# A change to a kernel

A Trainium2 kernel in raw Bass. Each change is traced through the code before it is run; then its result is given, and at the end why.

## The inputs

From the reference program:

~~~python
kernel_name = 'mk_conv_attn_hybrid_d4_conv_nchw512_r4_acbb0f'
~~~

The reference program's inputs, by name, type and shape:

~~~text
x: float32 [16, 128, 16, 16]
L0_conv_conv_w: float32 [32, 128, 1, 1]
L0_conv_conv_b: float32 [32]
L0_conv_conv_k_w: float32 [1, 2, 1, 1]
L0_conv_conv_k_b: float32 [1]
L0_conv_conv_k2_w: float32 [1, 2, 1, 1]
L0_conv_conv_k2_b: float32 [1]
L0_conv_conv_kernel_w: float32 [25, 1, 1, 1]
L0_conv_conv_kernel_b: float32 [25]
L0_conv_conv_kernel2_w: float32 [9, 1, 1, 1]
L0_conv_conv_kernel2_b: float32 [9]
L0_conv_adap_bias: float32 [32]
L0_conv_atrous_bias: float32 [32]
L0_conv_fuse_w: float32 [128, 64, 1, 1]
L0_conv_fuse_b: float32 [128]
L2_attn_Wq: float32 [128, 128]
L2_attn_bq: float32 [128]
L2_attn_Wk: float32 [128, 128]
L2_attn_bk: float32 [128]
L2_attn_Wv: float32 [128, 128]
L2_attn_bv: float32 [128]
L2_attn_Wo: float32 [128, 128]
L2_attn_bo: float32 [128]
L2_ffn_router_w: float32 [8, 128]
L2_ffn_w_gate: float32 [8, 128, 256]
L2_ffn_w_up: float32 [8, 128, 256]
L2_ffn_w_down: float32 [8, 256, 128]
L3_attn_Wq: float32 [128, 128]
L3_attn_Wkv: float32 [256, 128]
L3_ffn_Wg: float32 [128, 8]
L3_ffn_W: float32 [8, 128, 512]
L3_ffn_V: float32 [8, 128, 512]
L3_ffn_W2: float32 [8, 512, 128]
~~~

## The kernel

This version passes the check below. Parts that the changes do not touch are left out, as marked.

~~~python
from contextlib import ExitStack
import concourse.bass as bass
from concourse import mybir
F32 = mybir.dt.float32
F32R = mybir.dt.float32r
U32 = mybir.dt.uint32
I32 = mybir.dt.int32
ALU = mybir.AluOpType
ACT = mybir.ActivationFunctionType
AX_X = mybir.AxisListType.X
P = 128
N, C, H, W = 16, 128, 16, 16
PIX = H * W
TOK = N * PIX
TILES = TOK // P
GN_GROUP = C // 32
CM = 32
# ... lines 18 to 29 left out
    def __init__(self, eng, sem, base=0):
        self.eng, self.sem, self.n = eng, sem, base
# ... lines 32 to 39 left out
    def sb(self, name, shape, dt=F32):
        return self.ctx.enter_context(self.nc.sbuf_tensor(name, shape, dt))
    def sem(self, name):
        s = self.ctx.enter_context(self.nc.semaphore(name))
        Kit.used.append(s)
        return s
# ... lines 46 to 65 left out
def pipeline(eng, stages, items, width=4):
# ... lines 67 to 69 left out
    def step(at, known=None):
        for lag, body in stages:
            item = None if known is None else known - lag
            if item is None or 0 <= item < items:
                body(at + -lag, item == 0, item == items - 1)
# ... lines 75 to 97 left out
def adaptive_conv(nc, top, x_dram, cw_dram, cb_dram, f1_dram, f2_dram, fuse_dram, ab_dram, fb_dram,
                  taps_dram, scal_dram):
    X, ps = top.X, top.ps
    with ExitStack() as ctx:
# ... lines 102 to 131 left out
        w_in, taps_in = k.sem("w_in"), k.sem("taps_in")
# ... lines 133 to 135 left out
        std_ready, xn_ready = k.sem("std_ready"), k.sem("xn_ready")
# ... lines 137 to 170 left out
        def _(act):
# ... lines 172 to 175 left out
            def normed(pair):
                for a in range(2):
                    n = 2 * pair + a
                    last = nc.scalar.activation(xn[:, bass.ds(n * PIX, PIX)], X[:, bass.ds(n * PIX, PIX)], ACT.Identity,
                                                bias=shift[:, bass.ds(n, 1)], scale=top.rstd[:, bass.ds(n, 1)])
                last.then_inc(xn_ready, 1)
            def features(pair, b):
                act.wait_ge(feat_ps, pair + 1)
                src = ps[:, b, :].rearrange("p (n r c) -> p n r c", n=2, c=W)
                for q in range(QUADS):
                    rows = slice(q * CM, (q + 1) * CM)
# ... lines 187 to 190 left out
            def lone_taps(pair):
                for a in range(2):
                    n = 2 * pair + a
                    act.wait_ge(wimg_used, n + 1)
                    for t in LONE:
                        last = nc.scalar.activation(wimg[:, a, t, :], f1[:], ACT.Copy,
                                                    scale=gk[:, 0, bass.ds(n, 1), t])
# ... lines 198 to 212 left out
        def _(pe):
# ... lines 214 to 218 left out
            pe.wait_ge(w_in, 7 * 16)
# ... lines 220 to 223 left out
            def features(pair, b):
                pe.wait_ge(xn_ready, pair + 1)
# ... lines 226 to 254 left out
        def _(dve):
# ... lines 256 to 259 left out
            for q in range(QUADS):
                for t in range(TAP_TILES):
                    (row, col), real = tap_of(t, q)
                    rows = slice(q * CM, (q + 1) * CM)
# ... lines 264 to 283 left out
            nc.vector.scalar_tensor_tensor(shift[:], top.mean[:], -1.0, top.rstd[:], ALU.mult,
                                           ALU.mult).then_inc(shift_ready, 1)
            nc.vector.tensor_tensor(pooled[:], pooled[:], top.rstd[:], ALU.mult).then_inc(pooled_ready, 1)
            dve.wait_ge(g_ps, 1)
            dve.wait_ge(w_in, 7 * 16)
# ... lines 289 to 291 left out
            for m in range(2):
# ... lines 293 to 302 left out
                nc.vector.scalar_tensor_tensor(gk[:, m, :, :], kimg[:], 0.0, each(counts[:, m, :]), ALU.max,
                                               ALU.mult).then_inc(gk_ready, 1)
# ... lines 305 to 341 left out
def box_conv(nc, top, load_next):
    X, T, ps = top.X, top.T, top.ps
    PH, PW = H + 2, W + 2
    with ExitStack() as ctx:
# ... lines 346 to 351 left out
        rows = k.sb("rows", [P, 4, PH * W])
# ... lines 353 to 357 left out
        pad_ready, rows_half, rows_ready, mid_ready, tok_ps, tok_ready = (
            k.sem(s) for s in ("pad_rd", "rows_half", "rows_rd", "mid_rd", "tok_ps", "tok_rd"))
        MEAN, VAR = ps[:, 4, 0:N], ps[:, 4, N:2 * N]
        image = lambda n: X[:, bass.ds(n * PIX, PIX)]
# ... lines 362 to 366 left out
        def _(act):
            act.wait_ge(var_ps, 1)
            nc.scalar.activation(top.rstd[:], VAR, ACT.Sqrt, bias=top.eps5[:]).then_inc(std_ready, 1)
            act.wait_ge(norm_ready, 1)
            act.sem_inc(tok_ready, 4)
            def normed(at, first, last):
                act.wait_ge(rows_ready, at.n + 1)
                inner = pad[:, at.b4, :].rearrange("p (r c) -> p r c", c=PW)[:, 1:1 + H, 1:1 + W]
                nc.scalar.activation(inner, image(at.n).rearrange("p (r c) -> p r c", c=W), ACT.Identity,
                                     bias=shift[:, bass.ds(at.n, 1)],
                                     scale=top.rstd[:, bass.ds(at.n, 1)]).then_inc(pad_ready, 1)
            def tokens(at, first, last):
                act.wait_ge(tok_ps, at.n + 5)
                nc.scalar.activation(T[:, bass.ds(2 * at.n, 2), :].rearrange("p t c -> p (t c)"),
                                     ps[:, at.b4, 0:2 * P], ACT.Copy).then_inc(tok_ready, 1)
# ... lines 382 to 392 left out
        def _(pe):
# ... lines 394 to 398 left out
            def transpose(at, first, last):
                pe.wait_ge(mid_ready, at.n + 1)
                pe.wait_ge(tok_ready, at.n + 1)
                for half in range(2):
                    o = ps[:, at.b4, half * P:(half + 1) * P]
                    row = half * P
                    nc.tensor.matmul(o, rows[:, at.b4, row:row + P], top.ident[:], start=True, stop=False)
                    nc.tensor.matmul(o, rows[:, at.b4, row + 2 * W:row + 2 * W + P], top.ident[:], start=False,
                                     stop=False)
                    ins = nc.tensor.matmul(o, mid[:, at.b4, row:row + P], top.ident[:], start=False, stop=True)
                ins.then_inc(tok_ps, 1)
            pipeline(pe, [(0, transpose)], N)
        @block.vector
        def _(dve):
# ... lines 413 to 416 left out
            step(variances(nc, step, stats, dev[:], sq[:], PIX))
            dve.wait_ge(mean_ps, 1)
            step(nc.vector.tensor_copy(top.mean[:], MEAN))
            step(nc.vector.tensor_tensor(dev[:], mean_c[:], top.mean[:], ALU.subtract))
            step(nc.vector.tensor_tensor(dev[:], dev[:], dev[:], ALU.mult))
# ... lines 422 to 424 left out
            nc.vector.scalar_tensor_tensor(shift[:], top.mean[:], -1.0, top.rstd[:], ALU.mult,
                                           ALU.mult).then_inc(norm_ready, 1)
            def row_sums(at, first, last):
# ... lines 428 to 430 left out
                o = rows[:, at.b4, :].rearrange("p (r c) -> p r c", c=W)
# ... lines 432 to 434 left out
            def statistics(at, first, last):
                dve.wait_ge(tok_ready, at.n + 5)
                token_statistics(nc, top, at.n)
            pipeline(dve, [(0, row_sums), (3, statistics)], N)
def keep_warm(nc, top, products, bank, rhs=None):
    rhs = top.T[:].rearrange("p t c -> p (t c)") if rhs is None else rhs
    for _ in range(products):
        nc.tensor.matmul(top.ps[:, bank, :], top.ident[:], rhs[:, 0:512], start=True, stop=True)
def prepare_norm(nc, top, block, k, tag):
    chain, var_ready, std_ready, norm_ready = (
        k.sem(f"{tag}_{s}") for s in ("ln_chain", "ln_var_rd", "ln_std_rd", "ln_rd"))
    tmp = k.sb(f"{tag}_ln_tmp", [P, TILES])
    def on_vector(dve):
        step = Chain(dve, chain)
# ... lines 449 to 453 left out
    def on_scalar(act):
        act.wait_ge(var_ready, 1)
        nc.scalar.activation(top.ln_rstd[:], top.ln_rstd[:], ACT.Sqrt, bias=top.eps5[:]).then_inc(std_ready, 1)
    return on_vector, on_scalar
def wait_apart(eng, sem, value, passed):
    eng.wait_ge(sem, value)
    eng.sem_inc(passed, 1)
def image_loop(eng, body):
    body(0, 0, True, False)
    with eng.Fori(0, (N - 2) // 2) as i:
        for b in (1, 2):
            body(2 * i + b, b % 2, False, False)
    body(N - 1, (N - 1) % 2, False, True)
class AttentionWeights:
    def __init__(self, k):
        self.wq = k.sb("wq", [P, 2, P])
        self.wk = k.sb("wk", [P, 2, P])
        self.wv = k.sb("wv", [P, P])
        self.wo = k.sb("wo", [P, P])
        self.bq = k.sb("bq", [P, 2])
        self.bk = k.sb("bk", [P, 2])
        self.bv = k.sb("bv", [P, 1])
        self.bo = k.sb("bo", [P, 2, P])
        self.loaded = k.sem("attention_weights_in")
    def load(self, sp, wq, wk, wv, wo, bq, bk, bv, bo):
        for dst, src in ((self.wq, wq), (self.wk, wk)):
            sp.dma_start(dst[:].rearrange("p g c -> p (g c)"), src).then_inc(self.loaded, 16)
        for dst, src in ((self.wv, wv), (self.wo, wo), (self.bq, bq), (self.bk, bk), (self.bv, bv)):
            sp.dma_start(dst[:], src).then_inc(self.loaded, 16)
        for t in range(2):
            sp.dma_start(self.bo[:, t, :], bo.partition_broadcast(P)).then_inc(self.loaded, 16)
def softmax_attention(nc, top, weights):
    T, ps, ident = top.T, top.ps, top.ident
    NH, HD = 8, 16
# ... lines 488 to 493 stand in the diff
        bq, bk, bv, bo = weights.bq, weights.bk, weights.bv, weights.bo
        w_in = weights.loaded
        upper = k.sb("upper", [P, 1])
# ... lines 497 to 512 stand in the diff
        prob = k.sb("prob", [P, NH, 2, PIX])
        heads_T = k.sb("heads_T", [P, 2, PIX])
# ... lines 515 to 543 stand in the diff
            pool.wait_ge(chain2, 1)
# ... lines 545 to 558 stand in the diff
            nc.scalar.activation(warm[:], top.eps5[:], ACT.Exp)
            act.wait_ge(w_in, 9 * 16)
            act.wait_ge(masks_ready, 1)
            act.wait_ge(zeros_ready, 2)
            def transposed(m, b):
                act.wait_ge(xT_ps, m + 1)
                nc.scalar.activation(xT[:, b, :], XT, ACT.Copy).then_inc(xT_ready, 1)
# ... lines 566 to 627 stand in the diff
            pe.wait_ge(w_in, 9 * 16)
            def transpose(m, b, first=False):
                pe.wait_ge(xn_ready, m + 1)
                if not first:
                    pe.wait_ge(v_ready, m)
# ... lines 633 to 699 stand in the diff
                last.then_inc(heads_ps, 1)
            def heads_to_channels(n):
                pe.wait_ge(heads_ready, n + 1)
                for t in range(2):
                    last = nc.tensor.transpose(ATT[:, t * P:(t + 1) * P], heads[:, t, :], ident[:])
                last.then_inc(att_ps, 1)
            def output(n):
                pe.wait_ge(att_ready, n + 1)
                for t in range(2):
# ... lines 709 to 759 stand in the diff
        def _(dve):
            step = Chain(dve, chain)
# ... lines 762 to 808 stand in the diff
                                        inv[:].unsqueeze(2).broadcast_to([P, 2 * NH, HD]),
                                        ALU.mult).then_inc(heads_ready, 1)
            def add_output(n):
                dve.wait_ge(out_ps, n + 1)
# ... lines 813 to 843 stand in the diff
        last = nc.vector.bn_stats(top.ln_stats[:, bass.ds(t, 1), :].rearrange("p a s -> p (a s)"),
                                  top.T[:, bass.ds(t, 1), :].rearrange("p a c -> p (a c)"))
    return last
class Moe:
    E, TOP = 8, 2
    SLOT_TILES = (TOP * TOK + E * (P - 1)) // P
    def __init__(self, nc, k, hidden, tag):
        self.F = hidden
        self.tag = tag
        self.split = 2 * hidden > 512
        if self.split:
            self.w_high, self.w_low = (k.sb(f"{tag}_{s}", [P, self.E, 2 * hidden], F32R) for s in ("w_high", "w_low"))
        else:
            self.w_in = k.sb(f"{tag}_w_in", [P, self.E, 2 * hidden])
        self.w_out = k.sb(f"{tag}_w_out", [P, self.E, hidden // P, C])
        self.gather = k.sb(f"{tag}_gather", [P, self.SLOT_TILES], U32)
        self.scatter = k.sb(f"{tag}_scatter", [P, self.SLOT_TILES], U32)
        self.expert = k.sb(f"{tag}_expert", [P, self.SLOT_TILES], I32)
        self.weight = k.sb(f"{tag}_weight", [P, self.TOP, TILES])
        self.weights_in = k.sem(f"{tag}_weights_in")
        self.xn_dram = nc.dram_tensor(f"{tag}_normed", [TOK, C], F32, kind="Internal").ap()
        self.y_dram = nc.dram_tensor(f"{tag}_results", [TOK * self.TOP, C], F32, kind="Internal").ap()
class WeightSplit:
# ... lines 867 to 872 left out
    def piece(self, w, at):
        return w[:, bass.ds(at.round, 1), at.b * self.moe.F:(at.b + 1) * self.moe.F].rearrange("p e f -> p (e f)")
    def load(self, sp):
        sp.sem_inc(self.low_ready, 2)
        def body(at, first, last):
            sp.wait_ge(self.low_ready, at.n + 1)
            sp.dma_start(self.raw[:, at.b, :], self.piece(self.dram, at)).then_inc(self.loaded[at.b], 16)
        pipeline(sp, [(0, body)], N, 2)
    def high(self, act):
        def body(at, first, last):
            act.wait_ge(self.loaded[at.b], 16 * (at.round + 1))
            self.nc.scalar.activation(self.piece(self.moe.w_high, at), self.raw[:, at.b, :],
                                      ACT.Copy).then_inc(self.high_ready, 1)
        return body
    def low(self, pool):
        def body(at, first, last):
            pool.wait_ge(self.high_ready, at.n + 1)
            self.nc.gpsimd.tensor_tensor(self.piece(self.moe.w_low, at), self.raw[:, at.b, :],
                                         self.piece(self.moe.w_high, at), ALU.subtract).then_inc(self.low_ready, 1)
        return body
def linear_attention(nc, top, wq_dram, wkv_dram, moe, w_in_dram):
    T, ps, ident = top.T, top.ps, top.ident
    NH, HD = 8, 16
    EPS = 1e-6
    AW = C + NH
    with ExitStack() as ctx:
# ... lines 899 to 903 left out
        xT = k.sb("e_xT", [P, 2, PIX])
        q_exp = k.sb("e_q_exp", [P, PIX])
        q_pos = k.sb("e_q_pos", [P, PIX])
        q = k.sb("e_q", [P, 2, PIX])
# ... lines 908 to 912 left out
        inv = k.sb("e_inv", [P, 2, NH])
        heads = k.sb("e_heads", [P, 2, 2, C])
        w_in, chain, chain_pool, own_ready, ones_ready = (
            k.sem(f"e_{s}") for s in ("w_in", "chain", "chain_pool", "own_rd", "ones_rd"))
        xn_ready, xT_ps, xT_ready, q_ps, kv_ps, q_parts, kv_parts, qf_ready, kf_ready = (
            k.sem(f"e_{s}") for s in ("xn_rd", "xT_ps", "xT_rd", "q_ps", "kv_ps", "q_parts", "kv_parts",
                                      "qf_rd", "kf_rd"))
        sum_ps, sum_ready, out_ps, inv_ready, heads_ready, tok_ready = (
            k.sem(f"e_{s}") for s in ("sum_ps", "sum_rd", "out_ps", "inv_rd", "heads_rd", "tok_rd"))
        XT = lambda b: ps[:, 4 * b, 0:PIX]
        Q = lambda b: ps[:, 4 * b, PIX:2 * PIX]
        KV = lambda b: ps[:, 4 * b + 1, :].rearrange("p (t w c) -> p t w c", t=2, w=2)
        SUM = lambda b: ps[:, 4 * b + 2, 0:C + 1]
        OUT = lambda b: ps[:, 4 * b + 3, 0:2 * AW].rearrange("p (t c) -> p t c", t=2)
        block = ctx.enter_context(nc.Block())
        norm_on_vector, norm_on_scalar = prepare_norm(nc, top, block, k, "e")
        split = WeightSplit(nc, k, moe, w_in_dram)
        @block.sync
        def _(sp):
            sp.dma_start(wq[:], wq_dram).then_inc(w_in, 16)
            sp.dma_start(wkv[:], wkv_dram).then_inc(w_in, 16)
            split.load(sp)
        @block.gpsimd
        def _(pool):
# ... lines 937 to 945 left out
            pool.sem_inc(tok_ready, 2)
            def add_output(at, first, last):
                pool.wait_ge(heads_ready, at.n + 3)
                t = T[:, bass.ds(2 * at.n, 2), :]
                nc.gpsimd.tensor_tensor(t, t, heads[:, at.b], ALU.add).then_inc(tok_ready, 1)
            pipeline(pool, [(0, add_output), (0, split.low(pool))], N, 2)
        @block.scalar
        def _(act):
# ... lines 954 to 957 left out
            def transposed(at, first, last):
                act.wait_ge(xT_ps, at.n + 3)
                nc.scalar.activation(xT[:, at.b, :], XT(at.b), ACT.Copy).then_inc(xT_ready, 1)
            def parts(at, first, last):
# ... lines 962 to 964 left out
                nc.scalar.activation(q_pos[:], Q(at.b), ACT.Relu).then_inc(q_parts, 1)
# ... lines 966 to 973 left out
        def _(pe):
            pe.wait_ge(w_in, 2 * 16)
            pe.sem_inc(xT_ps, 2)
            pe.sem_inc(sum_ps, 2)
            pe.sem_inc(out_ps, 2)
            def transpose(at, first, last):
                pe.wait_ge(xn_ready, at.n + 1)
                pe.wait_ge(q_parts, at.n + 1)
                for t in range(2):
                    ins = nc.tensor.transpose(XT(at.b)[:, t * P:(t + 1) * P], xn[:, at.b, t, :], ident[:])
                ins.then_inc(xT_ps, 1)
            def project(at, first, last):
                pe.wait_ge(xT_ready, at.n + 1)
                pe.wait_ge(kv_parts, at.n + 1)
                nc.tensor.matmul(Q(at.b), wq[:], xT[:, at.b, :], start=True, stop=True).then_inc(q_ps, 1)
                for t in range(2):
                    ins = nc.tensor.matmul(KV(at.b)[:, t].rearrange("p w c -> p (w c)"),
                                           xT[:, at.b, t * P:(t + 1) * P], wkv[:], start=True, stop=True)
                ins.then_inc(kv_ps, 1)
            def sum_tokens(at, first, last):
                pe.wait_ge(kf_ready, at.n + 2)
                pe.wait_ge(sum_ready, at.n + 1)
                for t in range(2):
                    ins = nc.tensor.matmul(SUM(at.b), kf[:, at.b, t, :], v[:, at.b, t, :], start=(t == 0), stop=(t == 1))
                ins.then_inc(sum_ps, 1)
            def output(at, first, last):
                pe.wait_ge(sum_ready, at.n + 3)
                pe.wait_ge(heads_ready, at.n + 1)
                for t in range(2):
                    ins = nc.tensor.matmul(OUT(at.b)[:, t, :], q[:, at.b, t * P:(t + 1) * P], kv[:, at.b, :],
                                           start=True, stop=True)
                ins.then_inc(out_ps, 1)
            pipeline(pe, [(2, output), (-1, transpose), (0, project), (1, sum_tokens)], N, 2)
        @block.vector
        def _(dve):
# ... lines 1009 to 1014 left out
            def normed(at, first, last):
                dve.wait_ge(xT_ps, at.n + 1)
                for t in range(2):
                    tile = 2 * at.n + t
                    ins = nc.vector.tensor_scalar(
                        xn[:, at.b, t, :], T[:, bass.ds(tile, 1), :].rearrange("p t c -> p (t c)"),
                        top.ln_mean[:, bass.ds(tile, 1)], top.ln_rstd[:, bass.ds(tile, 1)], ALU.subtract, ALU.mult)
                ins.then_inc(xn_ready, 1)
# ... lines 1023 to 1030 left out
            def sums(at, first, last):
# ... lines 1032 to 1034 left out
                nc.vector.tensor_scalar(kv[:, at.b, C:], own[:, C:], SUM(at.b)[:, C:], None,
                                        ALU.mult).then_inc(sum_ready, 1)
            def normalise(at, first, last):
                dve.wait_ge(out_ps, at.n + 3)
                nc.vector.tensor_scalar(inv[:], OUT(at.b)[:, :, C:], EPS, None, ALU.add).then_inc(inv_ready, 1)
# ... lines 1040 to 1042 left out
                dve.wait_ge(tok_ready, at.n + 1)
                for t in range(2):
                    ins = nc.vector.tensor_tensor(
# ... lines 1046 to 1048 left out
                ins.then_inc(heads_ready, 1)
            def statistics(at, first, last):
                dve.wait_ge(tok_ready, at.n + 3)
                token_statistics(nc, top, at.n)
            pipeline(dve, [(2, normalise), (-2, normed), (0, features), (1, sums), (3, statistics)], N, 2)
def route(nc, top, moe, router_dram, w_in_dram, w_out_dram):
    T, ps, ident = top.T, top.ps, top.ident
    E, SLOT_TILES = moe.E, moe.SLOT_TILES
    TABLE = SLOT_TILES + SLOT_TILES % 2
    GROUP = 4
# ... lines 1059 to 1067 left out
    with ExitStack() as ctx:
        k = Kit(nc, ctx)
        sb = lambda name, shape, dt=F32: k.sb(f"{tag}_{name}", shape, dt)
        sem = lambda *names: [k.sem(f"{tag}_{s}") for s in names]
# ... lines 1072 to 1078 left out
        both = sb("both", [P, TILES, E])
# ... lines 1080 to 1092 left out
        part = sb("part", [P, 2, 2, TILES])
# ... lines 1094 to 1099 left out
        before = sb("before", [P, P])
# ... lines 1101 to 1108 left out
        router_in, xn_stored, chain, chain_pool, consts_ready = sem(
            "router_in", "xn_stored", "chain", "chain_pool", "consts_rd")
        xn_ready, xT_ps, xT_ready, logit_ps, logit_ready = sem("xn_rd", "xT_ps", "xT_rd", "logit_ps", "logit_rd")
# ... lines 1112 to 1118 left out
        norm_on_vector, norm_on_scalar = prepare_norm(nc, top, block, k, tag)
        @block.sync
        def _(sp):
            sp.dma_start(router[:], router_dram).then_inc(router_in, 16)
            groups = moe.xn_dram.rearrange("(p g t) c -> g p t c", p=P, t=GROUP)
            for g in range(TILES // GROUP):
                sp.wait_ge(xn_ready, g + 1)
# ... lines 1126 to 1143 left out
        def _(act):
# ... lines 1145 to 1165 left out
            def columns(g, b, first, last):
                act.wait_ge(tile_ready, g + 1)
                act.wait_ge(table_ps, g + 1)
                for t in range(GROUP):
                    ins = nc.scalar.activation(column[:, b, t], tile_hot[:, b, t], ACT.Copy,
# ... lines 1171 to 1301 left out
def experts(nc, top, moe):
    ps, ident = top.ps, top.ident
    F, SLOT_TILES = moe.F, moe.SLOT_TILES
    CHUNKS = F // P
    tag = moe.tag
    with ExitStack() as ctx:
        k = Kit(nc, ctx)
        sb = lambda name, shape, dt=F32: k.sb(f"{tag}_{name}", shape, dt)
        sem = lambda *names: [k.sem(f"{tag}_{s}") for s in names]
# ... lines 1311 to 1327 left out
        XT = lambda b: ps[:, 6, b * P:(b + 1) * P]
        HT = lambda b: ps[:, 4 + b, 0:F]
        Y = lambda b: ps[:, 7, b * C:(b + 1) * C]
# ... lines 1331 to 1443 left out
    T = top.T
# ... lines 1445 to 1481 left out
            def statistics(i):
                dve.wait_ge(added, i + 1)
                for t in range(i * STEP, (i + 1) * STEP):
                    nc.vector.bn_stats(top.ln_stats[:, t, :], T[:, t, :])
# ... lines 1486 to 1495 left out
def experts_layer(nc, top, moe, router_dram, w_in_dram, w_out_dram, out=None):
# ... lines 1497 to 1499 left out
class Top:
    def __init__(self, nc, ctx):
        k = Kit(nc, ctx)
        self.X = k.sb("X", [P, TOK])
        self.T = k.sb("T", [P, TILES, C])
        self.ps = ctx.enter_context(nc.psum_tensor("ps", [P, 8, 512], F32))
        self.ident = k.sb("ident", [P, P])
# ... lines 1507 to 1576 left out
        top = Top(nc, ctx)
# ... lines 1578 to 1603 left out
~~~

## The check

Each version is built for the chip and then run in the instruction-level simulator with its race detector on. The run must end, and the outputs must be finite and agree with the reference within bounds. A version can fail by a data race, a semaphore race, a deadlock, NaN or inf, wrong values, a read of memory that it has not written, or a refusal by the build. The simulator fills memory that was never written with NaN and refuses most reads of bytes that still belong to an earlier tile.

## Change 1, to the kernel above

~~~diff
--- before.py
+++ after.py
@@ -488,6 +488,7 @@
     HG = 4
     SCALE = HD ** -0.5
     ROW_MAX = HD
+    MAX_ORDER = (1, 2, 3, 0, 5, 6, 7, 4)
     with ExitStack() as ctx:
         k = Kit(nc, ctx)
         wq, wk, wv, wo = weights.wq, weights.wk, weights.wv, weights.wo
@@ -497,16 +498,15 @@
         lower = k.sb("lower", [P, 1])
         warm = k.sb("warm", [P, 1])
         one_row = k.sb("one_row", [P, 1])
-        bq_up = k.sb("bq_up", [P, 2])
-        bq_low = k.sb("bq_low", [P, 2])
         xn = k.sb("xn_c", [P, 2, 2, C])
         xT = k.sb("xT_c", [P, 2, PIX])
-        q_low = k.sb("q_low", [P, 2, 2, PIX], F32R)
-        q_up = k.sb("q_up", [P, 2, 2, PIX], F32R)
+        q32 = k.sb("q32", [P, 2, 2, PIX])
+        k32 = k.sb("k32", [P, 2, 2, PIX])
+        q_low = k.sb("q_low", [P, 2, PIX], F32R)
         qa = k.sb("qa", [P, 2, 2, PIX], F32R)
         qb = k.sb("qb", [P, 2, 2, PIX], F32R)
         ka = k.sb("ka", [P, 2, 2, PIX], F32R)
-        kl = k.sb("kl", [P, 2, 2, PIX])
+        kl = k.sb("kl", [P, 2, PIX])
         kb = k.sb("kb", [P, 2, 2, PIX], F32R)
         negmax = k.sb("negmax", [P, 2, 2, P])
         vaug = k.sb("vaug", [P, 2, 2, NH, 32])
@@ -515,29 +515,40 @@
         inv = k.sb("inv", [P, 2 * NH])
         heads = k.sb("heads", [P, 2, P])
         att = k.sb("att", [P, PIX])
-        masks_ready, chain, chain2, zeros_ready = (
-            k.sem(f"c_{s}") for s in ("masks", "chain", "chain2", "zeros"))
+        masks_ready, chain, chain2, zeros_ready, passed_pool = (
+            k.sem(f"c_{s}") for s in ("masks", "chain", "chain2", "zeros", "passed_pool"))
         xn_ready, xT_ps, xT_ready, q_ps, k_ps, v_ps = (
             k.sem(f"c_{s}") for s in ("xn_rd", "xT_ps", "xT_rd", "q_ps", "k_ps", "v_ps"))
-        q_low_ready, q_up_ready, qa_ready, ka_ready, kl_ready, kb_ready, v_ready = (
-            k.sem(f"c_{s}") for s in ("q_low_rd", "q_up_rd", "qa_rd", "ka_rd", "kl_rd", "kb_rd", "v_rd"))
+        q_ready, k_ready, q_low_ready, qa_ready, ka_ready, kl_ready, kb_ready, v_ready = (
+            k.sem(f"c_{s}") for s in ("q_rd", "k_rd", "q_low_rd", "qa_rd", "ka_rd", "kl_rd", "kb_rd", "v_rd"))
         max_ps, max_ready, maxT_ps, qb_ready, score_ps, prob_ready = (
             k.sem(f"c_{s}") for s in ("max_ps", "max_rd", "maxT_ps", "qb_rd", "score_ps", "prob_rd"))
-        passed_pool = k.sem("c_passed_pool")
         pv_ps, headsT_ready, heads_ps, inv_ready, heads_ready, att_ps, att_ready, out_ps, bo_added, tok_ready = (
             k.sem(f"c_{s}") for s in ("pv_ps", "headsT_rd", "heads_ps", "inv_rd", "heads_rd", "att_ps", "att_rd",
                                       "out_ps", "bo_added", "tok_rd"))
         Q = ps[:, 4, :].rearrange("p (g t) -> p g t", g=2)
+        HEADS = ps[:, 4, :].rearrange("p (t g c) -> p t g c", t=2, g=2)
+        ATT = ps[:, 4, 0:PIX]
+        OUT = ps[:, 4, PIX:2 * PIX]
         K = ps[:, 5, :].rearrange("p (g t) -> p g t", g=2)
         MAXT = K
         PV = ps[:, 6, :].rearrange("p (g t) -> p g t", g=2)
-        HEADS = ps[:, 6, :].rearrange("p (t g c) -> p t g c", t=2, g=2)
-        ATT = ps[:, 6, 0:PIX]
-        OUT = ps[:, 6, PIX:2 * PIX]
         XT = ps[:, 7, 0:PIX]
         V = ps[:, 7, PIX:2 * PIX]
         block = ctx.enter_context(nc.Block())
         norm_on_vector, norm_on_scalar = prepare_norm(nc, top, block, k, "c")
+        def periods(eng, body):
+            for n in range(2):
+                body(n, n % 2, n)
+            with eng.Fori(0, (N - 4) // 2) as i:
+                for c in (2, 3):
+                    body(2 * i + c, c % 2, None)
+            for n in range(N - 2, N):
+                body(n, n % 2, n)
+        def image_exists(known, ahead):
+            return known is None or 0 <= known + ahead < N
+        def images_up_to(n, known):
+            return n if known is None else min(n, N)
         @block.gpsimd
         def _(pool):
             nc.gpsimd.memset(vaug[:, 1], 0.0).then_inc(chain2, 1)
@@ -545,14 +556,32 @@
             nc.gpsimd.memset(vaug[:, 1, :, :, 0:1], 1.0).then_inc(zeros_ready, 1)
             pool.wait_ge(masks_ready, 1)
             pool.wait_ge(w_in, 9 * 16)
-            def keys_low(n, b, first, last):
-                wait_apart(pool, kl_ready, n + 1, passed_pool)
-                nc.gpsimd.tensor_scalar(kb[:, b], kl[:, b], upper[:], one_row[:], ALU.mult,
+            def splits(m, b, first=False):
+                if not first:
+                    pool.wait_ge(qa_ready, m)
+                wait_apart(pool, q_ready, m + 1, passed_pool)
+                nc.gpsimd.tensor_scalar(q_low[:], q32[:, b], lower[:], None, ALU.mult).then_inc(q_low_ready, 1)
+                pool.wait_ge(q_low_ready, m + 1)
+                if not first:
+                    pool.wait_ge(score_ps, NH * m - NH)
+                nc.gpsimd.tensor_tensor(qa[:, b], q32[:, b], q_low[:], ALU.subtract).then_inc(qa_ready, 1)
+                wait_apart(pool, k_ready, m + 1, passed_pool)
+                nc.gpsimd.tensor_copy(ka[:, b], k32[:, b]).then_inc(ka_ready, 1)
+                pool.wait_ge(ka_ready, m + 1)
+                if not first:
+                    pool.wait_ge(kb_ready, m)
+                nc.gpsimd.tensor_tensor(kl[:], k32[:, b], ka[:, b], ALU.subtract).then_inc(kl_ready, 1)
+                wait_apart(pool, kl_ready, m + 1, passed_pool)
+                nc.gpsimd.tensor_scalar(kb[:, b], kl[:], upper[:], one_row[:], ALU.mult,
                                         ALU.add).then_inc(kb_ready, 1)
-                pool.wait_ge(xn_ready, n + 1)
-                t = T[:, bass.ds(2 * n, 2), :]
+                pool.wait_ge(xn_ready, m + 1)
+                t = T[:, bass.ds(2 * m, 2), :]
                 nc.gpsimd.tensor_tensor(t, t, bo[:], ALU.add).then_inc(bo_added, 1)
-            image_loop(pool, keys_low)
+            splits(0, 0, True)
+            def period(n, b, known):
+                if image_exists(known, 1):
+                    splits(n + 1, 1 - b, known == 0)
+            periods(pool, period)
         @block.scalar
         def _(act):
             norm_on_scalar(act)
@@ -566,62 +595,59 @@
             def queries(m, b):
                 act.wait_ge(q_ps, m + 1)
                 for g in range(2):
-                    last = nc.scalar.activation(q_low[:, b, g], Q[:, g], ACT.Identity, bias=bq_low[:, g:g + 1],
-                                                scale=lower[:])
-                last.then_inc(q_low_ready, 1)
-            def queries_up(m, b):
-                act.wait_ge(qa_ready, m + 1)
-                for g in range(2):
-                    last = nc.scalar.activation(q_up[:, b, g], Q[:, g], ACT.Identity, bias=bq_up[:, g:g + 1],
-                                                scale=upper[:])
-                last.then_inc(q_up_ready, 1)
+                    last = nc.scalar.activation(q32[:, b, g], Q[:, g], ACT.Identity, bias=bq[:, g:g + 1])
+                last.then_inc(q_ready, 1)
             def keys(m, b):
                 act.wait_ge(k_ps, m + 1)
                 for g in range(2):
-                    last = nc.scalar.activation(ka[:, b, g], K[:, g], ACT.Identity, bias=bk[:, g:g + 1])
-                last.then_inc(ka_ready, 1)
-            def values(m, b):
+                    last = nc.scalar.activation(k32[:, b, g], K[:, g], ACT.Identity, bias=bk[:, g:g + 1])
+                last.then_inc(k_ready, 1)
+            def values(m, b, first=False):
                 act.wait_ge(v_ps, m + 1)
+                if not first:
+                    act.wait_ge(pv_ps, 2 * m - 2)
                 nc.scalar.activation(vaug[:, b, :, :, 1:1 + HD],
                                      V.rearrange("p (t h d) -> p t h d", t=2, d=HD), ACT.Copy).then_inc(v_ready, 1)
-            def exps(n, h, first):
+            def exps(n, h, known):
                 act.wait_ge(score_ps, NH * n + h + 1)
-                if not first:
+                if known != 0:
                     act.wait_ge(pv_ps, 2 * n - 1 + h // HG)
                 nc.scalar.activation(prob[:, h].rearrange("p t q -> p (t q)"), ps[:, h % 2, :], ACT.Exp,
                                      scale=SCALE).then_inc(prob_ready, 1)
-            transposed(0, 0)
-            queries(0, 0)
-            queries_up(0, 0)
-            keys(0, 0)
-            values(0, 0)
             def unnormed(n):
                 act.wait_ge(pv_ps, 2 * n + 2)
                 nc.scalar.activation(heads_T[:], PV, ACT.Copy).then_inc(headsT_ready, 1)
             def attention(n):
                 act.wait_ge(att_ps, n + 1)
                 nc.scalar.activation(att[:], ATT, ACT.Identity, bias=bv[:]).then_inc(att_ready, 1)
-            def image(n, b, first, last):
-                if not last:
-                    transposed(n + 1, 1 - b)
-                exps(n, 0, first)
-                if not last:
+            transposed(0, 0)
+            queries(0, 0)
+            keys(0, 0)
+            values(0, 0, True)
+            transposed(1, 1)
+            def period(n, b, known):
+                if image_exists(known, 1):
                     queries(n + 1, 1 - b)
-                exps(n, 1, first)
-                if not last:
+                exps(n, 0, known)
+                if image_exists(known, 1):
                     keys(n + 1, 1 - b)
-                if not first:
+                exps(n, 1, known)
+                if image_exists(known, 1):
+                    values(n + 1, 1 - b, known == 0)
+                exps(n, 2, known)
+                if known != 0:
+                    unnormed(n - 1)
+                exps(n, 3, known)
+                if image_exists(known, 2):
+                    transposed(n + 2, b)
+                exps(n, 4, known)
+                exps(n, 5, known)
+                if known != 0:
                     attention(n - 1)
-                exps(n, 2, first)
-                if not last:
-                    queries_up(n + 1, 1 - b)
-                exps(n, 3, first)
-                if not last:
-                    values(n + 1, 1 - b)
-                for h in range(4, NH):
-                    exps(n, h, first)
-                unnormed(n)
-            image_loop(act, image)
+                exps(n, 6, known)
+                exps(n, 7, known)
+            periods(act, period)
+            unnormed(N - 1)
             attention(N - 1)
         @block.tensor
         def _(pe):
@@ -633,67 +659,95 @@
                 for t in range(2):
                     last = nc.tensor.transpose(XT[:, t * P:(t + 1) * P], xn[:, b, t, :], ident[:])
                 last.then_inc(xT_ps, 1)
-            def project_q(m, b):
+            def project_q(m, b, known=None):
                 pe.wait_ge(xT_ready, m + 1)
+                if known is None or known > 1:
+                    pe.wait_ge(q_ready, m)
+                if known is None or known > 2:
+                    pe.wait_ge(tok_ready, m - 2)
                 for g in range(2):
                     last = nc.tensor.matmul(Q[:, g], wq[:, g, :], xT[:, b, :], start=True, stop=True)
                 last.then_inc(q_ps, 1)
-            def project_k(m, b):
+            def project_k(m, b, first=False):
+                if not first:
+                    pe.wait_ge(qb_ready, 2 * m - 1)
                 for g in range(2):
                     last = nc.tensor.matmul(K[:, g], wk[:, g, :], xT[:, b, :], start=True, stop=True)
                 last.then_inc(k_ps, 1)
             def project_v(m, b):
+                pe.wait_ge(xT_ready, m + 1)
                 for t in range(2):
                     last = nc.tensor.matmul(V[:, t * P:(t + 1) * P], xT[:, b, t * P:(t + 1) * P], wv[:],
                                             start=True, stop=True)
                 last.then_inc(v_ps, 1)
             def max_scores(m, b, h, first=False):
+                at = MAX_ORDER.index(h)
                 g, rows = h // HG, slice(32 * (h % HG), 32 * (h % HG) + 32)
-                if h == 0:
+                if at == 0:
                     pe.wait_ge(qa_ready, m + 1)
                     pe.wait_ge(ka_ready, m + 1)
-                if not first or h >= 2:
-                    pe.wait_ge(max_ready, NH * m + h - 1)
+                if not first or at >= 2:
+                    pe.wait_ge(max_ready, NH * m + at - 1)
+                def tile(t):
+                    ins = nc.tensor.matmul(ps[:, 2 + at % 2, t * PIX:(t + 1) * PIX],
+                                           qa[rows, b, g, t * P:(t + 1) * P], ka[rows, b, g, :],
+                                           start=True, stop=True)
+                    if t == 1:
+                        ins.then_inc(max_ps, 1)
+                return tile
+            def transpose_maxima(n, g):
                 for t in range(2):
-                    last = nc.tensor.matmul(ps[:, 2 + h % 2, t * PIX:(t + 1) * PIX],
-                                            qa[rows, b, g, t * P:(t + 1) * P], ka[rows, b, g, :],
-                                            start=True, stop=True)
-                last.then_inc(max_ps, 1)
-            def transpose_maxima(n):
-                pe.wait_ge(max_ready, NH * n + NH)
-                pe.wait_ge(kb_ready, n + 1)
-                for g in range(2):
-                    for t in range(2):
-                        last = nc.tensor.transpose(MAXT[:, g, t * P:(t + 1) * P], negmax[:, t, g, :], ident[:])
+                    last = nc.tensor.transpose(MAXT[:, g, t * P:(t + 1) * P], negmax[:, t, g, :], ident[:])
                 last.then_inc(maxT_ps, 1)
-            def scores(n, b, h, first):
+            def scores(n, b, h, known, maxima=()):
                 g, rows = h // HG, slice(32 * (h % HG), 32 * (h % HG) + 32)
-                if h == 0:
-                    pe.wait_ge(qb_ready, n + 1)
-                if not first or h >= 2:
+                if known != 0 or h >= 2:
                     pe.wait_ge(prob_ready, NH * n + h - 1)
-                if g == 1:
-                    nc.tensor.matmul(ps[:, h % 2, :], ka[:, b, g, 0:P], qa[:, b].rearrange("p g t -> p (g t)"),
-                                     start=True, stop=True)
-                for t in range(2):
+                def product(t, part):
                     o = ps[:, h % 2, t * PIX:(t + 1) * PIX]
                     keys = slice(t * P, (t + 1) * P)
-                    nc.tensor.matmul(o, ka[rows, b, g, keys], qa[rows, b, g, :], start=True, stop=False)
-                    last = nc.tensor.matmul(o, kb[rows, b, g, keys], qb[rows, b, g, :], start=False, stop=True)
-                last.then_inc(score_ps, 1)
-            def probs_v(n, b, g, first):
+                    if part == 0:
+                        nc.tensor.matmul(o, ka[rows, b, g, keys], qa[rows, b, g, :], start=True, stop=False)
+                        return
+                    ins = nc.tensor.matmul(o, kb[rows, b, g, keys], qb[rows, b, g, :], start=False, stop=True)
+                    if t == 1:
+                        ins.then_inc(score_ps, 1)
+                if not maxima:
+                    for t in range(2):
+                        product(t, 0)
+                        product(t, 1)
+                    return
+                beside = max_scores(*maxima[0])
+                product(0, 0)
+                beside(0)
+                product(0, 1)
+                beside(1)
+                if len(maxima) == 2:
+                    beside = max_scores(*maxima[1])
+                    product(1, 0)
+                    beside(0)
+                    product(1, 1)
+                    beside(1)
+                else:
+                    product(1, 0)
+                    product(1, 1)
+            def probs_v(n, b, g, known=None):
                 pe.wait_ge(prob_ready, NH * n + HG * (g + 1))
-                pe.wait_ge(v_ready, n + 1)
-                if g == 0 and not first:
-                    pe.wait_ge(tok_ready, n)
+                if g == 0:
+                    pe.wait_ge(v_ready, n + 1)
+                    if known != 0:
+                        pe.wait_ge(headsT_ready, n)
                 for t in range(2):
                     for j in range(HG):
                         last = nc.tensor.matmul(PV[32 * j:32 * j + 32, g, :], vaug[:, b, t, HG * g + j, :],
                                                 prob[:, HG * g + j, t, :], start=(t == 0), stop=(t == 1),
                                                 skip_group_check=True)
                 last.then_inc(pv_ps, 1)
-            def heads_to_tokens(n):
+            def heads_to_tokens(n, known):
                 pe.wait_ge(headsT_ready, n + 1)
+                pe.wait_ge(q_ready, images_up_to(n + 3, known))
+                if known is None or known > 1:
+                    pe.wait_ge(tok_ready, n)
                 for t in range(2):
                     for g in range(2):
                         last = nc.tensor.transpose(HEADS[:, t, g, :], heads_T[:, g, t * P:(t + 1) * P], ident[:])
@@ -709,51 +763,63 @@
                     last = nc.tensor.matmul(OUT[:, t * C:(t + 1) * C], att[:, t * P:(t + 1) * P], wo[:],
                                             start=True, stop=True)
                 last.then_inc(out_ps, 1)
-            keep_warm(nc, top, 2, 6)
+            keep_warm(nc, top, 4, 6)
             transpose(0, 0, True)
-            project_q(0, 0)
-            project_k(0, 0)
+            project_q(0, 0, 0)
+            project_k(0, 0, True)
             project_v(0, 0)
-            for h in range(NH):
-                max_scores(0, 0, h, True)
-            def image(n, b, first, last):
-                transpose_maxima(n)
-                if not last:
-                    transpose(n + 1, 1 - b)
-                if not first:
-                    heads_to_tokens(n - 1)
-                scores(n, b, 0, first)
-                if not last:
-                    project_q(n + 1, 1 - b)
-                scores(n, b, 1, first)
-                if not last:
-                    project_k(n + 1, 1 - b)
-                if not first:
+            transpose(1, 1)
+            for h in MAX_ORDER[:HG]:
+                for_head = max_scores(0, 0, h, True)
+                for t in range(2):
+                    for_head(t)
+            pe.wait_ge(max_ready, HG)
+            pe.wait_ge(k_ready, 1)
+            transpose_maxima(0, 0)
+            project_q(1, 1, 1)
+            project_k(1, 1)
+            def period(n, b, known):
+                following = image_exists(known, 1)
+                def early(*heads):
+                    return [(n, b, h, known == 0) for h in heads]
+                def late(*heads):
+                    return [(n + 1, 1 - b, h) for h in heads] if following else ()
+                pe.wait_ge(qb_ready, 2 * n + 1)
+                pe.wait_ge(kb_ready, n + 1)
+                scores(n, b, 0, known, early(5, 6))
+                if following:
+                    project_v(n + 1, 1 - b)
+                scores(n, b, 1, known, early(7))
+                if known != 0:
+                    probs_v(n - 1, 1 - b, 1)
+                scores(n, b, 2, known, early(4))
+                scores(n, b, 3, known)
+                pe.wait_ge(max_ready, NH * n + NH)
+                pe.wait_ge(k_ready, images_up_to(n + 2, known))
+                transpose_maxima(n, 1)
+                if known != 0:
+                    heads_to_tokens(n - 1, known)
+                if image_exists(known, 2):
+                    transpose(n + 2, b)
+                pe.wait_ge(qb_ready, 2 * n + 2)
+                scores(n, b, 4, known, late(1, 2))
+                if known != 0:
                     heads_to_channels(n - 1)
-                scores(n, b, 2, first)
-                if not last:
-                    project_v(n + 1, 1 - b)
-                scores(n, b, 3, first)
-                if not first:
+                scores(n, b, 5, known, late(3))
+                probs_v(n, b, 0, known)
+                scores(n, b, 6, known, late(0))
+                if known != 0:
                     output(n - 1)
-                def maxima(*heads):
-                    if not last:
-                        for h in heads:
-                            max_scores(n + 1, 1 - b, h)
-                maxima(0)
-                scores(n, b, 4, first)
-                maxima(1)
-                probs_v(n, b, 0, first)
-                maxima(2)
-                scores(n, b, 5, first)
-                maxima(3)
-                scores(n, b, 6, first)
-                maxima(4)
-                scores(n, b, 7, first)
-                maxima(5, 6, 7)
-                probs_v(n, b, 1, first)
-            image_loop(pe, image)
-            heads_to_tokens(N - 1)
+                scores(n, b, 7, known)
+                if following:
+                    pe.wait_ge(max_ready, NH * (n + 1) + HG)
+                    transpose_maxima(n + 1, 0)
+                if image_exists(known, 2):
+                    project_q(n + 2, b, None if known is None else known + 2)
+                    project_k(n + 2, b)
+            periods(pe, period)
+            probs_v(N - 1, (N - 1) % 2, 1)
+            heads_to_tokens(N - 1, N - 1)
             heads_to_channels(N - 1)
             output(N - 1)
         @block.vector
@@ -762,47 +828,36 @@
             nc.vector.memset(vaug[:, 0, :, :, 1:], 0.0)
             nc.vector.memset(vaug[:, 0, :, :, 0:1], 1.0).then_inc(zeros_ready, 1)
             nc.vector.memset(negmax[:], 0.0)
-            norm_on_vector(dve)
             rows = ident[:].rearrange("p (j r) -> p j r", r=32)
             XY = mybir.AxisListType.XY
             nc.vector.tensor_reduce(upper[:], rows[:, :, 0:HD], XY, ALU.add)
             nc.vector.tensor_reduce(lower[:], rows[:, :, HD:32], XY, ALU.add)
-            step(nc.vector.tensor_reduce(one_row[:], rows[:, :, ROW_MAX:ROW_MAX + 1], XY, ALU.add))
-            dve.wait_ge(w_in, 9 * 16)
-            nc.vector.tensor_scalar(bq_up[:], bq[:], upper[:], None, ALU.mult)
-            nc.vector.tensor_scalar(bq_low[:], bq[:], lower[:], None, ALU.mult).then_inc(masks_ready, 1)
-            def normed(m, b):
+            nc.vector.tensor_reduce(one_row[:], rows[:, :, ROW_MAX:ROW_MAX + 1], XY, ALU.add).then_inc(masks_ready, 1)
+            norm_on_vector(dve)
+            dve.wait_ge(masks_ready, 1)
+            def normed(m, b, early=False):
+                if not early:
+                    dve.wait_ge(xT_ps, m - 1)
                 for t in range(2):
                     tile = 2 * m + t
                     last = nc.vector.tensor_scalar(
                         xn[:, b, t, :], T[:, bass.ds(tile, 1), :].rearrange("p t c -> p (t c)"),
                         top.ln_mean[:, bass.ds(tile, 1)], top.ln_rstd[:, bass.ds(tile, 1)], ALU.subtract, ALU.mult)
                 last.then_inc(xn_ready, 1)
-            def queries(m, b):
-                dve.wait_ge(q_low_ready, m + 1)
-                for g in range(2):
-                    last = nc.vector.scalar_tensor_tensor(qa[:, b, g], Q[:, g], bq[:, g:g + 1], q_low[:, b, g],
-                                                          ALU.add, ALU.subtract)
-                last.then_inc(qa_ready, 1)
-            def keys(m, b):
-                dve.wait_ge(ka_ready, m + 1)
-                for g in range(2):
-                    last = nc.vector.scalar_tensor_tensor(kl[:, b, g], K[:, g], bk[:, g:g + 1], ka[:, b, g],
-                                                          ALU.add, ALU.subtract)
-                last.then_inc(kl_ready, 1)
             def maxima(m, h):
-                dve.wait_ge(max_ps, NH * m + h + 1)
+                at = MAX_ORDER.index(h)
+                dve.wait_ge(max_ps, NH * m + at + 1)
                 col = 32 * (h % HG) + ROW_MAX
                 nc.vector.tensor_reduce(negmax[:, :, h // HG, col:col + 1],
-                                        ps[:, 2 + h % 2, :].rearrange("p (t k) -> p t k", t=2), AX_X, ALU.max,
+                                        ps[:, 2 + at % 2, :].rearrange("p (t k) -> p t k", t=2), AX_X, ALU.max,
                                         negate=True).then_inc(max_ready, 1)
-            def queries_low(n, b):
-                dve.wait_ge(q_up_ready, n + 1)
-                dve.wait_ge(maxT_ps, n + 1)
-                nc.vector.tensor_tensor(qb[:, b], MAXT, q_up[:, b], ALU.add).then_inc(qb_ready, 1)
+            def queries_low(n, b, g):
+                dve.wait_ge(maxT_ps, 2 * n + g + 1)
+                nc.vector.scalar_tensor_tensor(qb[:, b, g], qa[:, b, g], upper[:], MAXT[:, g], ALU.mult,
+                                               ALU.add).then_inc(qb_ready, 1)
             def normalise(n):
                 dve.wait_ge(heads_ps, n + 1)
-                h = ps[:, 6, :].rearrange("p (h r) -> p h r", r=32)
+                h = ps[:, 4, :].rearrange("p (h r) -> p h r", r=32)
                 nc.vector.reciprocal(inv[:], h[:, :, 0]).then_inc(inv_ready, 1)
                 dve.wait_ge(inv_ready, n + 1)
                 nc.vector.tensor_tensor(heads[:].rearrange("p t (h d) -> p (t h) d", d=HD), h[:, :, 1:1 + HD],
@@ -813,31 +868,36 @@
                 dve.wait_ge(bo_added, n + 1)
                 t = T[:, bass.ds(2 * n, 2), :].rearrange("p t c -> p (t c)")
                 nc.vector.tensor_tensor(t, OUT, t, ALU.add).then_inc(tok_ready, 1)
+            def statistics(n):
                 dve.wait_ge(tok_ready, n + 1)
                 token_statistics(nc, top, n)
-            normed(0, 0)
-            queries(0, 0)
-            keys(0, 0)
-            for h in range(NH):
+            normed(0, 0, True)
+            normed(1, 1, True)
+            for h in MAX_ORDER[:HG]:
                 maxima(0, h)
-            def image(n, b, first, last):
-                if not last:
-                    normed(n + 1, 1 - b)
-                queries_low(n, b)
-                if not first:
+            queries_low(0, 0, 0)
+            def period(n, b, known):
+                if known is None or known > 1:
+                    statistics(n - 2)
+                for h in MAX_ORDER[HG:]:
+                    maxima(n, h)
+                if image_exists(known, 2):
+                    normed(n + 2, b)
+                queries_low(n, b, 1)
+                if known != 0:
                     normalise(n - 1)
-                if not last:
-                    queries(n + 1, 1 - b)
-                    keys(n + 1, 1 - b)
-                    maxima(n + 1, 0)
-                if not first:
+                if image_exists(known, 1):
+                    for h in MAX_ORDER[:HG]:
+                        maxima(n + 1, h)
+                if known != 0:
                     add_output(n - 1)
-                if not last:
-                    for h in range(1, NH):
-                        maxima(n + 1, h)
-            image_loop(dve, image)
+                if image_exists(known, 1):
+                    queries_low(n + 1, 1 - b, 0)
+            periods(dve, period)
             normalise(N - 1)
+            statistics(N - 2)
             add_output(N - 1)
+            statistics(N - 1)
 def token_statistics(nc, top, n):
     for a in range(2):
         t = 2 * n + a
~~~

### Trace

1. Hunks in order.
   - `MAX_ORDER = (1, 2, 3, 0, 5, 6, 7, 4)` is added.
   - Buffers: `bq_up`, `bq_low`, `q_up` go; `q32`, `k32` (two slots) come; `q_low`, `kl` shrink to one slot.
   - Semaphores: `q_up_ready` goes; `q_ready`, `k_ready` come.
   - PSUM: `HEADS`, `ATT`, `OUT` move from bank 6 to bank 4, beside `Q`. `periods`, `image_exists`, `images_up_to` are new.
   - Pool takes `splits`. Scalar writes `q32`, `k32` and delays `unnormed`, `attention`. Tensor interleaves maxima with scores, transposes maxima per g, and delays `probs_v` g=1. Vector reorders masks, maxima, `queries_low` per g, and `statistics`.

2. Space, per partition: removed 16 + 2048 + 4096 + 2048 = 8208 bytes; added 4096 + 4096 = 8192. Usage falls by 16 bytes.

3. Loop coverage, N=16. `periods` runs 0, 1, then i=0..5 giving 2..13, then 14, 15. With `known=None` the largest look-ahead is 13+2=15, which exists. At 14, `image_exists(14, 2)` is false and `image_exists(14, 1)` true; at 15 both are false. `statistics(n - 2)` covers 0..13 in periods 2..15; the tail adds 14 and 15.

4. Masks. `one_row` now carries `masks_ready`; `upper` and `lower` precede it on the same queue. Vector waits `masks_ready` 1 before its own read of `upper`; Pool waits it too. Vector's removed `w_in` wait went with its reads of `bq` and `bk`, which Scalar now reads after `w_in`. No read of `bq` or `bk` is orphaned.

5. Arithmetic. `q_low` is the rounded q in rows 16..31 of each head block and 0 above, so `qa` holds the rounded q in upper rows and the residual in lower ones. `kb` is kl in upper rows and 1 in row 16. `qb` = `qa*upper + MAXT` gives the high part plus the negated maximum in row 16 (`ROW_MAX`). The old products come back. `queries_low` has one PSUM input (`MAXT`), which the Trainium skill's PSUM page permits. Pool operands are all SBUF.

6. Are the single slots `q_low` and `kl` safe at m=1, where `known == 0` passes `first=True` and skips `qa_ready` >= 1? `splits(0)` issues the subtract into `qa`, then the copy, and waits `ka_ready` 1 and `kl_ready` 1. The subtract is earlier on Pool than the copy that increments `ka_ready`, so the wait for `ka_ready` 1 shows that `q_low` is consumed before its rewrite. For `kl`, the reader `kb` precedes `q_low`(1), whose `q_low_ready` 2 is waited before the rewrite. RAW pairs have direct waits: `q_low_ready`, `ka_ready`, `kl_ready`. It holds.

7. Slot reuse of `qa`, `ka`, `kb`. `splits(m)` waits `score_ps` 8m-8, i.e. all scores of m-2. Vector's reads of `qa` for m-2 precede that, since Tensor waits `qb_ready` 2(m-2)+2 before score 4. At m=1 the slot is new.
   `q32`: `queries(n+1)` overwrites image n-1. It waits `q_ps` n+2, from `project_q(n+1)` at the end of Tensor period n-1, after `late(1, 2)` waited `qa_ready` n+1. For `k32`, the same period began with `kb_ready` >= n. Both close.

8. Bank 4. `project_q(m)` waits `q_ready` m and `tok_ready` m-2. In period n, m=n+2 and `tok_ready` n means `add_output(n-1)` has read `OUT`. m=2 skips it, and no output exists in period 0; m=3 waits 1. `heads_to_tokens(n-1)` waits `q_ready` n+2, so `Q` of n+1 is read (n=1: 3; n=15: min(17,16)=16). `ATT` waits `heads_ready`, `OUT` waits `att_ready`. No two engines meet there.

9. Bank 5. Prologue: `transpose_maxima(0, 0)` after `k_ready` 1; `project_k(1)` waits `qb_ready` 1. Period n: g=1 transposes wait `k_ready` n+2; `qb_ready` 2n+2 is waited before `transpose_maxima(n + 1, 0)`; `project_k(n+2)` waits 2n+3. Reader and writer alternate cleanly.

10. Banks 2 and 3. Index `at` follows 1,2,3,0,5,6,7,4. Tensor issues early 5,6 (at 4,5), 7, 4, then late 1,2,3,0; Vector reads in the same order. The wait 8m+at-1 covers reader at-2 of that bank; at=0 waits 8m-1, index 6 of the previous image.
    `negmax` g=0 is rewritten in period n after `maxT_ps` 2n+1 was seen; g=1 after 2(n-1)+2.
    Row tiles: the PSUM page warns of different row tiles in one bank. A bank's two score parts share `rows`, and a change of head waits on `prob_ready` or `max_ready`. The interleaved maxima sit in other banks, so a `start=True` there cannot clear score bits.

11. Bank 6 and `prob`. `probs_v(n,0)` waits `headsT_ready` n, so `PV` of n-1 is copied. `probs_v(n-1,1)` writes the other half, with each start confined to its quadrant j. `exps(n, 0..3)` waits `pv_ps` 2n-1 and heads 4..7 wait 2n, matching the delayed g=1 read. `values(n+1)` waits `pv_ps` 2n, freeing `vaug` of n-1.
    `heads_T`, `heads`, `att`: each rewrite follows a Tensor signal issued after the previous reader.

12. Bank 7. `project_v(m)` waits `xT_ready` m+1; `transpose(m)` waits `v_ready` m. In period n these are `xT_ready` n+2 and `v_ready` n+2, both reachable. `normed(m)` waits `xT_ps` m-1, freeing `xn` of m-2. `keep_warm` reads `T` of images 0 and 1; Pool's bias add comes after `q_ready` 1, which descends from Tensor work behind those products.

13. Is there a cycle in a middle period n? Tensor starts with `qb_ready` 2n+1 and `kb_ready` n+1, both from period n-1. Scalar gets `q_ps` n+2, exp 0, keys, exp 1; `values` needs `pv_ps` 2n, issued right after score 1. Tensor's `max_ready` 8n+8 needs only Vector's first four maxima. `transpose(n+2)` needs `normed(n+2)`, ahead of `queries_low(n, 1)`. Pool's `splits(n+1)` needs `q_ready` n+2, `k_ready` n+2 and `score_ps` 8n, all earlier. Late index 2 waits for Vector past `normalise(n-1)`, whose `heads_ps` is already issued. `attention(n-1)` follows exp 5, and `heads_to_channels` stands before score 5. `add_output(n-1)` follows maxima issued before `output`. `queries_low(n+1,0)` then feeds `project_k`. The order is acyclic.
    In the tail, `probs_v(15,1)`, `unnormed(15)`, `heads_to_tokens`, `normalise`, `attention`, `output`, `add_output` chain forward.

14. Semaphores: each new one has a single incrementing engine. `passed_pool` is only incremented, by Pool. `Kit` and `Chain` internals are partly left out.

15. Weighing: no fault was found. The riskiest new access is sharing bank 4 between `Q` and `HEADS`/`ATT`/`OUT`, closed by `pe.wait_ge(q_ready, images_up_to(n + 3, known))` and `pe.wait_ge(tok_ready, m - 2)`. Next is the m=1 reuse of `q_low`, closed by the `ka_ready` wait behind the subtract. The forecast is that the check passes.

Verdict before the run: it passes the check (chance of passing: 84 in 100).

### Result

The version passed the check. It also gave the right result on a Trainium2 chip.

## Why change 1 passed

A near version failed with a data race:

~~~text
PsumBankConflict: PSUM bank conflict (core 0): PE WRITE(ps) and the earlier DVE READ(ps) both use PSUM bank 4, partitions 0-31, and nothing orders them: the earlier instruction is DVE instruction #599 and engine PE is only synchronized with DVE instructions through #598.
Prior Instruction I-3601 : DVE TensorTensor wait:S[c_bo_added]>=15 out=[dt.float32@T_set+3584:[[4096, 128], [1, 256]]] in=[dt.float32@ps_set+2304:[[4096, 128], [1, 256]], dt.float32@T_set+3584:[[4096, 128], [1, 256]]] op=AluOpType.add  update:S[c_tok_rd]++1
[cut]
~~~

From that version to this one (the hunks that bear on the fault; 8 others are left out):

~~~diff
--- before.py
+++ after.py
@@ -746,4 +747,6 @@
                 pe.wait_ge(headsT_ready, n + 1)
                 pe.wait_ge(q_ready, images_up_to(n + 3, known))
+                if known is None or known > 1:
+                    pe.wait_ge(tok_ready, n)
                 for t in range(2):
                     for g in range(2):
~~~

Bank 4 holds `Q`, `HEADS`, `ATT` and `OUT`. The easiest place to break is the tail. For most images `project_q` separates reuse: its `pe.wait_ge(tok_ready, m - 2)` puts `add_output(m-3)` before the tensor engine's next writes. No image 16 or 17 exists, so that wait is absent at the end. `q_ready` capped at 16 by `images_up_to` says nothing about reads of `OUT`.

The line that holds is in `heads_to_tokens`: `pe.wait_ge(tok_ready, n)`. The call `heads_to_tokens(N - 1, N - 1)` waits for 15, so `add_output(14)` has read `OUT`.

The near version lacked it. Its message names the vector engine's read at `ps_set+2304` = 4·512 + 256, which is `OUT`, with `T_set+3584` = 28·128 and `c_bo_added` >= 15: `add_output(14)`. The tensor write is not named; it is likely the first transpose of `heads_to_tokens(15)`. Instruction #598 is likely the multiply in `normalise(14)`, seen through `heads_ready`; the read #599 follows it.

The rule comes from the message and the Trainium skill's PSUM page: two engines on one bank and 32-partition quadrant need an order. This version passed in the simulator and gave the right result on a chip.

The trace in hindsight. The forecast was right. Step 8 decided it for the middle images: `project_q(n+2)` waits `tok_ready` n, so `add_output(n-1)` is done. Step 15 is false where it says that bank 4 is closed by the `q_ready` wait and `pe.wait_ge(tok_ready, m - 2)`: neither orders the read of `OUT` by `add_output(14)` before the writes of `heads_to_tokens(15)`. Step 8's conclusion "No two engines meet there" holds, but it closed the tail with "n=15: min(17,16)=16", a wait on `Q` only. Neither step 8 nor step 15 cites the guard `pe.wait_ge(tok_ready, n)` in `heads_to_tokens`, which covers image 15. Step 15 did name bank 4 as the riskiest access. Step 14 leaves `Kit` and `Chain` partly unseen; the pass shows no fault there.

To carry over. When PSUM outputs move into a bank that another pipeline stage also writes, find for each write the wait covering the last read. Repeat this for the final images, where the stage that carried the wait no longer runs.
